# A change to a kernel

A Trainium2 kernel in raw Bass. Each change is traced through the code before it is run; then its result is given, and at the end why.

## The inputs

From the reference program:

~~~python
kernel_name = 'mk_gnn_resnorm_d4_gnn_r8_876eb9'
~~~

The reference program's inputs, by name, type and shape:

~~~text
x: float32 [12500, 64]
src: int32 [212500]
dst: int32 [212500]
edge_attr_3: float32 [212500, 3]
edge_attr_64: float32 [212500, 64]
edge_weight: float32 [212500]
edge_weight_n2: float32 [212500]
L0_gnn_W1: float32 [64, 64]
L0_gnn_b1: float32 [64]
L0_gnn_W2: float32 [64, 64]
L0_gnn_b2: float32 [64]
L1_gnn_W_fc: float32 [64, 64]
L1_gnn_W_fcr: float32 [64, 64]
L1_gnn_loop_W: float32 [64, 64]
L2_gnn_W: float32 [64, 64]
L2_gnn_b: float32 [64]
L2_gnn_deg_coeff: float32 [2]
L2_gnn_coeff_param: float32 [3]
L2_gnn_scale_param: float32 [1]
L3_gnn_Wd1: float32 [3, 64]
L3_gnn_bd1: float32 [64]
L3_gnn_g1: float32 [64]
L3_gnn_b1: float32 [64]
L3_gnn_Wd2: float32 [64, 64]
L3_gnn_bd2: float32 [64]
L3_gnn_g2: float32 [64]
L3_gnn_b2: float32 [64]
L3_gnn_W1: float32 [64, 64]
L3_gnn_W2: float32 [64, 64]
L3_gnn_W3: float32 [64, 64]
~~~

## The kernel

This version passes the check below. Parts that the changes do not touch are left out, as marked.

~~~python
import concourse.bass as bass
from concourse import mybir
from contextlib import ExitStack
F32 = mybir.dt.float32
I32 = mybir.dt.int32
BF16 = mybir.dt.bfloat16
U16 = mybir.dt.uint16
ALU = mybir.AluOpType
ACT = mybir.ActivationFunctionType
AX = mybir.AxisListType
P = 128
F = 64
# ... lines 13 to 17 left out
T = 64
TL = 26
NT = -(-E // (P * 2 * T)) * 2 * T
NCH = NT // T
EP = P * NT
# ... lines 23 to 29 left out
def gnn_resnorm(nc, x_in, src_0, dst_0, attr3_0, attr64_0, attr64T_0, w_0, w2_0, W, out):
    top = ExitStack()
    unique = [0]
    def alloc(ctx, name, shape, dt=F32):
        unique[0] += 1
        return ctx.enter_context(nc.sbuf_tensor(f"{name}_{unique[0]}", shape, dt))
# ... lines 36 to 39 left out
    def sem(name):
        unique[0] += 1
        phase_sems.append(nc.alloc_semaphore(name=f"{name}_{unique[0]}"))
# ... lines 43 to 80 left out
    keep = {o: keeps[:, n, :] for n, o in enumerate("ds")}
# ... lines 82 to 108 left out
    def constants():
# ... lines 110 to 118 left out
        with ExitStack() as c, nc.Block() as block:
            tp = ps(c, "wt_ps", [P, P])
            mean = alloc(c, "mean_d2", [P, 1])
# ... lines 122 to 264 left out
        def dve(self, dve, i, b):
            for k in range(T // KC):
                n = (i * 2 + b) * (T // KC) + k
                if not (isinstance(n, int) and n < 2):
                    dve.wait_ge(self.used, n - 1)
                for d, oh in self.oh[k % 2].items():
                    w = oh.shape[2]
                    v = self.dig[d][:, bass.ds(n * KC, KC)].unsqueeze(2).to_broadcast([P, KC, w])
                    u = self.iota[:, 0:w].unsqueeze(1).to_broadcast([P, KC, w])
                    t = dve.tensor_tensor(oh[:, :, :], v, u, ALU.is_equal)
                t.then_inc(self.ready, 1)
# ... lines 276 to 321 left out
        stored, back = sem("ptr_stored"), sem("ptr_back")
# ... lines 323 to 387 left out
    def sort_edges(first_row, key, second, third, fill=False):
# ... lines 389 to 397 left out
        with ExitStack() as c, nc.Block() as block:
# ... lines 399 to 403 left out
            if fill:
                rows_in = [sem(f"sort_rows{b}") for b in range(2)]
                tail_key, tail_end, tail_row, tail, filled, kept, fprep = (
# ... lines 407 to 422 left out
            idx = [alloc(c, f"sidx{b}", [P, T], I32) for b in range(2)]
# ... lines 424 to 433 left out
            def _(sp):
                def load(i, b):
# ... lines 436 to 440 left out
                    for h in range(2):
                        part = cols(spread, i * 2 + b)[:, h * T // 2:(h + 1) * T // 2, :]
                        sp.dma_start(part, zeros[:, :, :]).then_inc(zd, 16)
                def load_rows(i, b):
                    if not zero(i):
                        sp.wait_ge(moved[b], i * 16 * T)
                    sp.dma_start(recs[b][:, :, 0:F], cols(sums[0:EP, :], chunk(i * 2 + b))).then_inc(rows_in[b], 16)
# ... lines 448 to 464 left out
                sp.wait_ge(zd, 16 * (2 * NCH + 1))
            @block.gpsimd
            def _(pool):
# ... lines 468 to 474 left out
                if fill:
                    pool.iota(pos_i[:, :], pattern=[[1, NT]], base=0, channel_multiplier=NT).then_inc(fprep, 1)
                    pool.wait_ge(tail_key, 16)
                    pool.indirect_dma_start(elast[:, :], None, flat["end_d"].rearrange("(n a) -> n a", a=1),
                                            bass.IndirectOffsetOnAxis(ap=klast[:, 1:2], axis=0)).then_inc(tail_end, 16)
                    pool.wait_ge(tail_end, 16)
                    pool.indirect_dma_start(after[:, 0:F], None, sums,
                                            bass.IndirectOffsetOnAxis(ap=elast[:, 0:1], axis=0)).then_inc(tail_row, 16)
                def scatter(i, b):
# ... lines 484 to 486 left out
                    for j in range(T):
                        if j % (T // 4) == 0:
                            pool.wait_ge(idx_r, (i * 2 + b) * 4 + j // (T // 4) + 1)
                            pool.sem_inc(started, 1)
# ... lines 491 to 495 left out
                for b in range(2):
                    pool.wait_ge(moved[b], NCH // 2 * 16 * T)
            @block.scalar
            def _(act):
                def pack(i, b):
# ... lines 501 to 503 left out
                    for n in range(3):
# ... lines 505 to 507 left out
                        act.activation(d, s, ACT.Copy).then_inc(copied, 1)
                    act.wait_ge(copied, (i * 2 + b + 1) * 3)
                    act.sem_inc(packed, 1)
                def turned(ch, g, z):
# ... lines 512 to 514 left out
                    act.activation(ohT[z][:, :, :], pT[z][:, :, :], ACT.Copy).then_inc(tev, 1)
                def step(i, b):
                    ch = i * 2 + b
                    turned(ch, 0, 0)
                    for g in range(NGP):
                        if g + 1 < NGP:
                            turned(ch, g + 1, (g + 1) % 2)
                        for h in range(2):
                            act.wait_ge(placed, ch * NP2 + 2 * g + h + 2)
                            act.activation(place[:, :], pP[:, :], ACT.Copy).then_inc(pev, 1)
                        if g == (0 if zero(ch) else GF if fill else 3 * NGP // 4):
                            pack(i, b)
                act.wait_ge(placed, 1)
                act.activation(place[:, :], pP[:, :], ACT.Copy).then_inc(pev, 1)
                pairs(act, step)
            @block.vector
            def _(dve):
# ... lines 532 to 535 left out
                dve.sem_inc(const, 1)
# ... lines 537 to 567 left out
                def step(i, b, last=False):
# ... lines 569 to 572 left out
                    for g in range(NGP):
# ... lines 574 to 590 left out
                        if g % 4 == 3:
# ... lines 592 to 595 left out
                            dve.tensor_copy(idx[b][:, 16 * n:16 * n + 16], pos[:, 16 * n:16 * n + 16]).then_inc(idx_r, 1)
                    dve.wait_ge(idx_r, ch * 4 + 4)
                def fill_part(i, b, g):
                    ch = i * 2 + b
                    if g == GF:
                        dve.wait_ge(rows_in[b], i * 16 + 16)
                        dve.wait_ge(kept, ch + 1)
                        c0 = chunk(ch) * T
                        dve.tensor_copy(nxp[:, :], nx[:, bass.ds(c0, T)]).then_inc(fprep, 1)
                        dve.tensor_copy(ec[:, :], epos[:, bass.ds(c0, T)]).then_inc(fprep, 1)
# ... lines 606 to 611 left out
                    if g == FE - 1:
                        t.then_inc(tail, 1)
                        dve.wait_ge(tail, ch + 1)
                        dve.tensor_copy(after[:, :], recs[b][:, 0, 0:F + 1]).then_inc(kept, 1)
                        dve.sem_inc(filled, 1)
                if fill:
                    dve.wait_ge(fprep, 1)
                    dve.tensor_scalar(nx[:, :], share[:, :], 0.0, None, ALU.is_equal).then_inc(fprep, 1)
                    dve.scalar_tensor_tensor(epos[:, :], share[:, :], 0.0, pos_i[:, :], ALU.is_gt, ALU.mult).then_inc(fprep, 1)
# ... lines 621 to 669 left out
                def step(i, b):
                    ch = i * 2 + b
                    turn(ch, 0, b)
                    equal(ch, 0)
                    for g in range(NGP):
                        if g + 1 < NGP:
                            turn(ch, g + 1, b)
                        rows_of(ch, g, 0, b)
                        if g + 1 < NGP:
                            equal(ch, g + 1)
                        rows_of(ch, g, 1, b)
                pairs(pe, step)
    def edge_weights(c, block, free, src_c, dst_c, tiles):
# ... lines 683 to 686 left out
        def _(act):
            link = linker(act, "act")
            act.wait_ge(free, 1)
# ... lines 690 to 694 left out
            act.sem_inc(ax, 1)
# ... lines 696 to 699 left out
        def _(dve):
# ... lines 701 to 705 left out
            dve.sem_inc(ax, 1)
# ... lines 707 to 712 left out
            dve.sem_inc(pr, 1)
# ... lines 714 to 741 left out
    def masks(o, keys, c, block, pt, raw_in=None, src_c=None):
# ... lines 743 to 758 left out
        def _(dve):
# ... lines 760 to 762 left out
            kp = keep[o]
# ... lines 764 to 766 left out
            link(dve.tensor_reduce(out=m[:, :], in_=kp[:, :], op=ALU.min, axis=AX.X))
            link(dve.memset(ab[:, :], 0.0))
            link(dve.tensor_scalar(ab[:, :], ab[:, :], m[:, 0:1], None, ALU.add))
            dve.sem_inc(bc, 1)
# ... lines 771 to 777 left out
            link(dve.tensor_scalar(share[:, :], nx[:, :], -1.0, 1.0, ALU.mult, ALU.add))
            link(dve.tensor_tensor(share[:, :], share[:, :], cnt, ALU.mult))
            link(dve.tensor_scalar(nx[:, :], nx[:, :], NOROW, None, ALU.mult))
            link(dve.tensor_tensor(nx[:, :], nx[:, :], col[:, :], ALU.add))
            link(dve.tensor_reduce(out=m[:, :], in_=nx[:, :], op=ALU.min, axis=AX.X))
            link(dve.tensor_scalar(first_n[:, :], m[:, :], 1.0, None, ALU.add))
            link(dve.tensor_copy(rowf[:, :], rowb[:, :]))
            link(dve.tensor_tensor(m[:, :], m[:, :], rowf[:, :], ALU.add))
            link(dve.tensor_copy(end0[o][:, :], m[:, :]))
            dve.wait_ge(tr, 1)
            link(dve.tensor_copy(aT[o][:, :], pt))
            if src_c is not None:
                dve.sem_inc(done, 1)
                dve.wait_ge(raw_in, 32)
        @block.tensor
        def _(pe):
            pe.wait_ge(bc, 1)
            pe.transpose(pt, ab[:, :], ident[:, :]).then_inc(tr, 1)
# ... lines 796 to 802 stand in the diff
            pool.wait_ge(idx_in[b], (i + 1) * 16)
            pool.sem_inc(go, 1)
# ... lines 805 to 811 stand in the diff
        with eng.Fori(1, n // 2) as i:
            step(i, 0)
            step(i, 1)
    class Distances:
        def __init__(self, c, name, first, per, pa, gb, ss):
            S = lambda n: sem(f"dist_{name}_{n}")
            self.first, self.per = first * QUARTER, per
            self.a3_in, self.a3_T, self.a3_s, self.y1, self.y1_s = S("a3_in"), S("a3_T"), S("a3_s"), S("y1"), S("y1_s")
            self.sq, self.ln, self.ge, self.tr, self.ts, self.y2, self.y2_s = (S(n) for n in ("sq", "ln", "ge", "tr", "ts", "y2", "y2_s"))
            self.k, self.stored, self.var, self.sd = S("dve"), S("stored"), S("var"), S("sd")
            self.a3 = alloc(c, "a3", [P, P])
            self.a3T = alloc(c, "a3T", [F + 1, P])
            self.Y, self.SQ = alloc(c, "Y", [P, DW, F]), alloc(c, "SQ", [P, DW, F])
            self.yT = alloc(c, "yT", [P, 4, P])
            self.ss, self.gb, self.pa = ss, gb, pa
# ... lines 827 to 830 left out
        def start(self, dve):
            dve.memset(self.a3[:, :], 0.0).then_inc(self.k, 1)
            dve.memset(self.a3T[:, :], 1.0).then_inc(self.k, 1)
            for n, v in enumerate(("g1", "b1", "g2", "b2")):
                dve.tensor_copy(self.gb[:, n, :], dist_v[v][:, :]).then_inc(self.gb_in, 1)
            dve.wait_ge(self.gb_in, 4)
        def load(self, sp, i, b, k):
# ... lines 838 to 842 left out
            src = attr3_in.rearrange("(p t) f -> p (t f)", p=P)[:, bass.ds(ch * DW * 3 + self.first * 3, DW * 3)]
            sp.dma_start(self.a3[:, 0:DW * 3], src).then_inc(self.a3_in, 16)
        def store(self, sp, i, b, k):
            ch = (i * 2 + b) * self.per + k
            sp.wait_ge(self.ge, ch * 2 + 2)
            sp.dma_start(cols(dists, ch, DW, self.first), self.Y[:, :, :]).then_inc(self.stored, 16)
# ... lines 849 to 875 left out
        def act(self, act, i, b, k):
            self.act_first(act, i, b, k)
            self.act_second(act, i, b, k)
        def act_first(self, act, i, b, k):
            ch = (i * 2 + b) * self.per + k
            act.wait_ge(self.a3_T, ch + 1)
            act.activation(self.a3T[0:F, :], self.pa[0:F, :], ACT.Copy).then_inc(self.a3_s, 1)
# ... lines 883 to 886 left out
            act.activation(flat_(self.Y), flat_(self.p1), ACT.Copy).then_inc(self.y1_s, 1)
# ... lines 888 to 893 left out
            for g in range(2):
                act.wait_ge(self.tr, ch * 2 + g + 1)
                act.activation(self.yT[:, :, :], self.pt[:, :, :], ACT.Copy).then_inc(self.ts, 1)
                act.wait_ge(self.y2, ch * 2 + g + 1)
                act.activation(self.Y[:, 8 * g:8 * g + 8, :].rearrange("p a f -> p (a f)"),
                               self.p2[:, :, :].rearrange("p a f -> p (a f)"), ACT.Copy).then_inc(self.y2_s, 1)
# ... lines 900 to 907 left out
        def dve(self, dve, i, b, part, h):
            ch = (i * 2 + b) * self.per + part
            k = [ch * 12 + 6 * h + 2]
            def link(ins):
                ins.then_inc(self.k, 1)
                k[0] = k[0] + 1
                dve.wait_ge(self.k, k[0])
            Y, ss = self.Y, self.ss
            dve.wait_ge(self.sq, ch * 2 + h + 1)
            link(dve.reduce_sum(ss, self.SQ[:, :, :], axis=AX.X))
            link(dve.tensor_scalar(ss, ss, 1.0 / F, EPS, ALU.mult, ALU.add))
            dve.sem_inc(self.var, 1)
            dve.wait_ge(self.sd, ch * 2 + h + 1)
            link(dve.reciprocal(ss, ss))
            link(dve.tensor_tensor(Y[:, :, :], Y[:, :, :], ss.unsqueeze(2).to_broadcast([P, DW, F]), ALU.mult))
            for n, op in ((2 * h, ALU.mult), (2 * h + 1, ALU.add)):
                v = self.gb[:, n, :].unsqueeze(1).to_broadcast([P, DW, F])
                link(dve.tensor_tensor(Y[:, :, :], Y[:, :, :], v, op))
            dve.sem_inc(self.ln, 1)
# ... lines 927 to 940 left out
    def permute(name, table, to):
        w = table.shape[1]
        idx_in, rows_in, stored = ([sem(f"perm_{name}_{n}{b}") for b in range(2)] for n in ("idx", "rows", "out"))
        go = sem(f"perm_{name}_go")
        with ExitStack() as c, nc.Block() as block:
            idx = [alloc(c, f"idx{b}", [P, T], I32) for b in range(2)]
            rows = [alloc(c, f"rows{b}", [P, T, w]) for b in range(2)]
            @block.sync
            def _(sp):
                def step(i, b):
                    if not isinstance(i, int) or i:
                        sp.wait_ge(rows_in[b], i * 16 * T)
                    sp.dma_start(idx[b][:, :], cols(perm, i * 2 + b)).then_inc(idx_in[b], 16)
                    if not isinstance(i, int) or i or b:
                        store(*((i - 1, 1) if b == 0 else (i, 0)))
                def store(i, b):
                    sp.wait_ge(rows_in[b], (i + 1) * 16 * T)
                    sp.dma_start(cols(to, i * 2 + b), rows[b][:, :, :]).then_inc(stored[b], 16)
                pairs(sp, step)
                store(NCH // 2 - 1, 1)
                for b in range(2):
                    sp.wait_ge(stored[b], NCH // 2 * 16)
            @block.gpsimd
            def _(pool):
                gathers(pool, table, idx, rows, idx_in, rows_in, lambda e, i, b: e.wait_ge(stored[b], i * 16), go, T, NCH)
    @phase
    def turn_attr(table, to):
        W_ = TL // 2 * P
        side_in, stored = ([sem(f"turn_{n}{b}") for b in range(2)] for n in ("in", "out"))
        turned, copied = sem("turn_done"), sem("turn_copied")
        with ExitStack() as c, nc.Block() as block:
# ... lines 972 to 975 left out
            def _(sp):
                def store(ch, i, b):
                    sp.wait_ge(copied, ch + 1)
                    sp.dma_start(to[:, bass.ds(ch * W_, W_)], out_[b][:, :]).then_inc(stored[b], 16)
                def step(i, b):
                    ch = i * 2 + b
                    if not isinstance(i, int) or i:
                        sp.wait_ge(turned, ch - 1)
                    sp.dma_start(side[b][:, :, :], cols(table, ch, TL)).then_inc(side_in[b], 16)
                    if not isinstance(i, int) or i or b:
                        store(ch - 1, i, 1 - b)
# ... lines 987 to 992 left out
                def step(i, b):
                    pe.wait_ge(side_in[b], (i + 1) * 16)
                    if not isinstance(i, int) or i:
                        pe.wait_ge(copied, i * 2 + b - 1)
                    for h in range(TL // 2):
                        t = pe.transpose(pt[b][:, h, :], side[b][:, 2 * h:2 * h + 2, :].rearrange("p a f -> p (a f)"), ident[:, :])
                    t.then_inc(turned, 1)
                pairs(pe, step, NT // TL)
            @block.scalar
            def _(act):
                def step(i, b):
                    act.wait_ge(turned, i * 2 + b + 1)
                    if not isinstance(i, int) or i:
                        act.wait_ge(stored[b], i * 16)
                    act.activation(out_[b][:, :], pt[b][:, 0:TL // 2, :].rearrange("p h e -> p (h e)"), ACT.Copy).then_inc(copied, 1)
# ... lines 1008 to 1017 left out
        for name, table, to in (("w", w_0, w_in), ("w2", w2_0, w2_in)):
# ... lines 1019 to 1024 left out
    def sum_pass(name, o, idx_arr, table, to, last, first, per, mean=False, hist=None, beside=()):
        S = lambda n: [sem(f"{name}_{n}{b}") for b in range(2)]
        idx_in, rows_in, stored = S("idx"), S("rows"), S("stored")
        scanned, carried, go = sem(f"{name}_scanned"), sem(f"{name}_carried"), sem(f"{name}_go")
        shared, meant = sem(f"{name}_shared"), sem(f"{name}_meant")
        with ExitStack() as c, nc.Block() as block:
            idx = [alloc(c, f"idx{b}", [P, T], I32) for b in range(2)]
# ... lines 1032 to 1035 left out
            share_p = held[:, 896:896 + T].bitcast(F32)
            gb = gains[:, 0:2, :].rearrange("p a (b f) -> p (a b) f", f=F)
            dist = Distances(c, name, first, per, pa, gb, ss)
# ... lines 1039 to 1044 left out
            for part in beside:
                part(c, block, gains[0:F + 1, 3, :], cnt)
            @block.sync
            def _(sp):
                def load(i, b):
                    if not isinstance(i, int) or i:
                        sp.wait_ge(rows_in[b], i * 16 * T)
                    sp.dma_start(idx[b][:, :], cols(idx_arr, i * 2 + b)).then_inc(idx_in[b], 16)
                    if per == 1:
                        dist.load(sp, i, b, 0)
                def step(i, b):
                    load(i, b)
                    if not isinstance(i, int) or i or b:
                        bb, ii = (1, i - 1) if b == 0 else (0, i)
                        store(ii, bb)
                    if per == 2:
                        dist.load(sp, i, b, 0)
                def store(i, b):
                    if per == 2:
                        dist.load(sp, i, b, 1)
                        dist.store(sp, i, b, 0)
                    if mean:
                        sp.wait_ge(meant, i * 2 + b + 1)
                    else:
                        sp.wait_ge(scanned, i * 2 + b + 1)
                    sp.dma_start(cols(to[0:EP, :], i * 2 + b), rows[b][:, :, :]).then_inc(stored[b], 16)
                    dist.store(sp, i, b, per - 1)
                pairs(sp, step)
                store(NCH // 2 - 1, 1)
                for b in range(2):
                    sp.wait_ge(stored[b], NCH // 2 * 16)
                sp.wait_ge(dist.stored, NCH * per * 16)
            @block.gpsimd
            def _(pool):
                if cnt:
                    cnt.consts(pool)
                gathers(pool, table, idx, rows, idx_in, rows_in, lambda e, i, b: e.wait_ge(stored[b], i * 16), go, T, NCH)
            @block.tensor
            def _(pe):
                def step(i, b):
                    dist.pe_first(pe, i, b, 0)
                    if cnt:
                        cnt.pe(pe, i, b)
                    dist.pe_second(pe, i, b, 0)
                    if per == 2:
                        dist.pe_first(pe, i, b, 1)
                        dist.pe_second(pe, i, b, 1)
                if cnt:
                    cnt.pe_begin(pe)
                pairs(pe, step)
# ... lines 1095 to 1097 left out
            def _(act):
                def step(i, b):
                    for k in range(per):
                        dist.act(act, i, b, k)
                pairs(act, step)
            @block.vector
            def _(dve):
                dist.start(dve)
                dve.memset(last[:, :], 0.0).then_inc(carried, 1)
                def scan(i, b):
                    ch = i * 2 + b
                    dist.dve(dve, i, b, 0, 0)
                    if cnt:
                        cnt.dve(dve, i, b)
                    dve.wait_ge(rows_in[b], (i + 1) * 16 * T)
                    dve.wait_ge(carried, ch + 1)
                    k = keep_p[:, bass.ds(ch * T, T)]
# ... lines 1115 to 1117 left out
                    t.then_inc(scanned, 1)
                    dve.wait_ge(scanned, ch + 1)
                    dve.tensor_copy(last[:, 0:F], rows[b][:, T - 1, :]).then_inc(carried, 1)
                    if mean:
                        dve.tensor_copy(share_p, share[:, bass.ds(ch * T, T)]).then_inc(shared, 1)
                        dve.wait_ge(shared, ch + 1)
                        dve.wait_ge(carried, ch + 2)
                        w = share_p.unsqueeze(2).to_broadcast([P, T, F])
                        dve.tensor_tensor(rows[b][:, :, :], rows[b][:, :, :], w, ALU.mult).then_inc(meant, 1)
                    dist.dve(dve, i, b, 0, 1)
                    if per == 2:
                        dist.dve(dve, i, b, 1, 0)
                        dist.dve(dve, i, b, 1, 1)
                link = linker(dve, "dve")
                link(dve.tensor_copy(keep_b[:, :], keep[o][:, :]))
                link(dve.tensor_copy(held[:, 0:NT // 2], keep_b[:, :].bitcast(I32)))
                if cnt:
                    cnt.digits(dve, link)
                pairs(dve, scan)
                if cnt:
                    cnt.dve_end(dve, link)
                if mean:
                    dve.tensor_copy(last[:, F:F + 1], last_n[:, :]).then_inc(carried, 1)
    @phase
# ... lines 1142 to 1161 stand in the diff
                def step(i, b):
                    if not isinstance(i, int) or i:
                        sp.wait_ge(rows_in[b], i * 16 * T)
                    sp.dma_start(idx[b][:, :], cols(idx_arr, i * 2 + b)).then_inc(idx_in[b], 16)
                    dist.load(sp, i, b, 0)
                    if not isinstance(i, int) or i or b:
                        store(*((i - 1, 1) if b == 0 else (i, 0)))
                def store(i, b):
                    dist.store(sp, i, b, 0)
# ... lines 1171 to 1182 stand in the diff
                    dist.pe_first(pe, i, b, 0)
                    dist.pe_second(pe, i, b, 0)
                pairs(pe, step)
            @block.scalar
            def _(act):
                def step(i, b):
                    ch = i * 2 + b
                    first = isinstance(i, int) and i == 0 and b == 0
                    dist.act(act, i, b, 0)
                    if first:
                        act.wait_ge(begun, 2)
                    else:
                        act.wait_ge(scanned, ch)
                    k = keep[o][:, bass.ds(ch * T, T)].unsqueeze(1).to_broadcast([P, FM, T])
                    act.activation(mask[:, :, 1:TB], k, ACT.Copy).then_inc(masked, 1)
                    act.wait_ge(rows_in[b], (i + 1) * 16 * T)
                    act.wait_ge(carried, ch + 1)
                    if not first:
                        act.wait_ge(out_made, ch)
                    act.activation(FB[:, :, 1:TB], rows[b].rearrange("p t f -> p f t"), ACT.Copy).then_inc(taken, 1)
                    if not mean:
                        if not first:
# ... lines 1205 to 1211 stand in the diff
                dve.memset(mask[:, :, 0:1], 0.0).then_inc(begun, 1)
                dve.memset(last[:, :], 0.0).then_inc(begun, 1)
                dve.memset(FB[:, :, 0], 0.0).then_inc(carried, 1)
                def step(i, b):
                    ch = i * 2 + b
                    first = isinstance(i, int) and i == 0 and b == 0
                    dist.dve(dve, i, b, 0, 0)
                    dist.dve(dve, i, b, 0, 1)
                    if mean:
                        dve.tensor_copy(share_p, share[:, bass.ds(ch * T, T)]).then_inc(shared, 1)
                    dve.wait_ge(masked, ch + 1)
                    dve.wait_ge(taken, ch + 1)
                    dve.wait_ge(carried, ch + 1)
                    for f0, f1 in thirds:
                        x = FB_flat[:, f0 * TB:f1 * TB]
                        t = dve.tensor_tensor_scan(x, mask_flat[:, 0:(f1 - f0) * TB], x, 0.0, ALU.mult, ALU.add)
                    t.then_inc(scanned, 1)
                    dve.wait_ge(scanned, ch + 1)
                    dve.tensor_copy(FB[:, :, 0], FB[:, :, T]).then_inc(carried, 1)
                    if mean:
                        if not first:
                            dve.wait_ge(stored, ch * 16)
# ... lines 1234 to 1243 stand in the diff
    @phase
    def moved_pass(last):
        NB, NM = 3, len(MOVED)
        at = [sum(MOVED[:n]) for n in range(NM)]
        rows_in = [sem(f"moved_rows{b}") for b in range(NB)]
        stored = [sem(f"moved_sums{b}") for b in range(NB)]
        taken, made, keeps_made, keyed, scanned, carried, col_out = (
            sem(f"moved_{n}") for n in ("taken", "consts", "keeps", "last_key", "scanned", "carried", "columns"))
        ends_in, ends_out, all_in, all_out = (sem(f"moved_{n}") for n in ("end_keys", "end_keys_out", "kept", "kept_T"))
        with ExitStack() as c, nc.Block() as block:
            rows = [alloc(c, f"rows{b}", [P, max(MOVED), RW]) for b in range(NB)]
            key0 = alloc(c, "key0", [P, 1], I32)
            held = {n: alloc(c, f"col_{n}", [P, NT], I32) for n in ("edge", "dst", "base")}
            col, till = alloc(c, "col", [P, NT], I32), alloc(c, "till", [P, NT])
# ... lines 1258 to 1261 left out
            kp = keep["s"]
            part = lambda a, n: a.rearrange("(p t) f -> p t f", p=P)[:, at[n]:at[n] + MOVED[n], :]
            @block.sync
            def _(sp):
                def load(n):
                    b = n % NB
                    if n >= NB:
                        sp.wait_ge(taken, 3 * (n - NB + 1))
                        sp.wait_ge(stored[b], n // NB * 16)
                    sp.dma_start(rows[b][:, 0:MOVED[n], :], part(moved_rows[0:EP, :], n)).then_inc(rows_in[b], 16)
                def store(n):
                    sp.wait_ge(carried, n + 2)
                    sp.dma_start(part(moved_rows[0:EP, :], n), rows[n % NB][:, 0:MOVED[n], :]).then_inc(stored[n % NB], 16)
                for n in range(NB):
                    load(n)
                for n in range(NM - 1):
                    store(n)
                    if n + NB < NM:
                        load(n + NB)
                sp.wait_ge(taken, 3 * NM)
# ... lines 1282 to 1285 left out
                store(NM - 1)
# ... lines 1287 to 1290 left out
            def _(pool):
# ... lines 1292 to 1295 left out
                for n, base in enumerate((1, -1)):
# ... lines 1297 to 1307 left out
            def _(act):
                for n in range(NM):
                    act.wait_ge(rows_in[n % NB], (n // NB + 1) * 16)
                    for k, name in enumerate(("edge", "dst", "base")):
                        d, s_ = held[name][:, at[n]:at[n] + MOVED[n]], rows[n % NB][:, 0:MOVED[n], (F, F + 2, F + 3)[k]]
# ... lines 1313 to 1316 left out
                        act.activation(d, s_, ACT.Copy).then_inc(taken, 1)
            @block.vector
            def _(dve):
# ... lines 1320 to 1322 left out
                for n in range(NM):
                    w, b = MOVED[n], n % NB
                    k, kc = rows[b][:, 0:w, F + 1].bitcast(I32), kp[:, at[n]:at[n] + w]
                    dve.wait_ge(rows_in[b], (n // NB + 1) * 16)
# ... lines 1327 to 1333 left out
                    if n == NM - 1:
# ... lines 1335 to 1338 left out
                        dve.sem_inc(ends_in, 1)
# ... lines 1340 to 1343 left out
                    t.then_inc(scanned, 1)
                    dve.wait_ge(scanned, n + 1)
# ... lines 1346 to 1349 left out
                link(dve.tensor_reduce(out=m[:, 0:1], in_=kp[:, 1:NT], op=ALU.min, axis=AX.X))
# ... lines 1351 to 1353 left out
                dve.sem_inc(all_in, 1)
# ... lines 1355 to 1363 left out
    TS = 26
    @phase
    def softmax_flat(name, idx_arr, table, side_arr, last, lastmax):
        NC = NT // TS
        W_ = 2 * F
        TB, HB, HF, SL = TS + 2, (TS + 2) * F // 2, F // 2, 4
        S = lambda n: [sem(f"{name}_{n}{b}") for b in range(2)]
        q = lambda n: sem(f"{name}_{n}")
        idx_in, rows_in = S("idx"), S("rows")
        go, side_in, formed, edged, seen, maxed, dk, valued, weighed, summed, carried = (q(n) for n in (
            "go", "side_in", "logits", "edge_columns", "running_maxima", "maxed", "steps", "valued", "weighed", "summed",
            "carried"))
        kills, act_step, expd, faded, copied, mstored, sstored, begun = (q(n) for n in (
            "kills", "act_step", "exponents", "faded", "by_edge", "mstored", "sstored", "begun"))
        with ExitStack() as c, nc.Block() as block:
            idx = [alloc(c, f"idx{b}", [P, TS], I32) for b in range(2)]
# ... lines 1380 to 1397 left out
            def _(sp):
# ... lines 1399 to 1403 left out
                def load_indices(i, b):
                    if not isinstance(i, int) or i:
                        sp.wait_ge(rows_in[b], i * 16 * TS)
                    sp.dma_start(idx[b][:, :], cols(idx_arr, i * 2 + b, TS)).then_inc(idx_in[b], 16)
                def step(i, b, last_step=False):
                    ch = i * 2 + b
                    load_side(i, b)
                    if not last_step:
                        load_indices(*((i, 1) if b == 0 else (i + 1, 0)))
                    if not isinstance(i, int) or i or b:
                        store(ch - 1)
                def store(ch):
                    sp.wait_ge(maxed, (ch + 1) * 2)
                    sp.dma_start(cols(maxes, ch, TS), M[:, :, :]).then_inc(mstored, 16)
                    sp.wait_ge(copied, (ch + 1) * 2)
                    sp.dma_start(cols(sums2[0:EP, :], ch, TS), DN[:, :, :]).then_inc(sstored, 16)
# ... lines 1420 to 1431 left out
            def _(pool):
                gathers(pool, table, idx, rows, idx_in, rows_in,
                        lambda e, i, b: e.wait_ge(valued, (i * 2 + b - 1) * 2), go, TS, NC)
            @block.scalar
            def _(act):
                def kill(ch):
                    k = neg[:, bass.ds(ch * TS, TS)].unsqueeze(1).to_broadcast([P, F, TS])
                    act.activation(kx[:, :, 1:TS + 1], k, ACT.Copy).then_inc(kills, 1)
                def fades(i, b, last_step=False):
# ... lines 1441 to 1454 left out
                    for s_ in range(2):
                        act.wait_ge(summed, ch * 2 + 2)
                        act.activation(DN[:, :, s_ * F:(s_ + 1) * F], by_edge(PV[:, s_, :, 1:TS + 1]), ACT.Copy).then_inc(copied, 1)
                act.wait_ge(begun, 4)
# ... lines 1459 to 1467 left out
            def _(dve):
                dve.memset(Hp[:, 0:1], -2 * BIG).then_inc(begun, 1)
                dve.memset(kx[:, :, 0:1], 0.0).then_inc(begun, 1)
                dve.memset(kx[:, :, TS + 1:TB], -2 * BIG).then_inc(begun, 1)
                dve.memset(PV[:, :, :, :], 0.0).then_inc(begun, 1)
                dve.memset(H_upto[:, :, TS], -BIG).then_inc(carried, 1)
                dve.wait_ge(begun, 4)
                def step(i, b):
# ... lines 1476 to 1485 left out
                    dve.wait_ge(rows_in[b], (i + 1) * 16 * TS)
# ... lines 1487 to 1529 left out
    def softmax_made(name, idx_arr, table, last, lastmax):
        NC = NT // TL
        TB, HB = TL + 2, (TL + 2) * F
        S = lambda n: [sem(f"{name}_{n}{b}") for b in range(2)]
        q = lambda n: sem(f"{name}_{n}")
        every_in, picked, rows_in, side_in = q("every_in"), q("picked"), S("rows"), S("side")
        go, formed, edged, seen, maxed, dk, valued, weighed, summed, carried = (q(n) for n in (
            "go", "logits", "edge_columns", "running_maxima", "maxed", "steps", "valued", "weighed", "summed", "carried"))
        kills, act_step, expd, faded, copied, mstored, sstored, begun = (q(n) for n in (
            "kills", "act_step", "exponents", "faded", "by_edge", "mstored", "sstored", "begun"))
        product, W2 = q("product"), TL // 2 * P
        with ExitStack() as c, nc.Block() as block:
            idx = [alloc(c, f"idx{b}", [P, TL], I32) for b in range(2)]
# ... lines 1543 to 1559 left out
            def _(sp):
                def load(i, b):
                    ch = i * 2 + b
                    def attr(array):
                        if not isinstance(i, int) or i:
                            sp.wait_ge(product, ch - 1)
                        sp.dma_start(attr_T[b].rearrange("p h e -> p (h e)"), array[:, bass.ds(ch * W2, W2)]).then_inc(side_in[b], 16)
# ... lines 1567 to 1571 left out
                def store(ch):
                    sp.wait_ge(maxed, ch + 1)
                    sp.dma_start(cols(maxes, ch, TL), M[:, :, :]).then_inc(mstored, 16)
                    sp.wait_ge(copied, (ch + 1) * 2)
                    sp.dma_start(cols(sums2[0:EP, :], ch, TL), DN[:, :, :]).then_inc(sstored, 16)
# ... lines 1577 to 1589 left out
            def _(pool):
                def gather(i, b):
# ... lines 1592 to 1601 left out
                def step(i, b):
                    pe.wait_ge(side_in[b], (i + 1) * 16)
                    if not isinstance(i, int) or i or b:
                        pe.wait_ge(formed, i * 2 + b)
                    for h in range(TL // 2):
                        t = pe.matmul(lg[:, h, :], attr_T[b][:, h, :], bd["fcr"][:, :], start=True, stop=True)
                    t.then_inc(product, 1)
# ... lines 1609 to 1634 left out
                def step(ch, b):
                    fades(ch, b)
                    kill(ch + 1)
                    back(ch)
# ... lines 1639 to 1703 left out
    def carry(name, o, src, last, lastmax, mean=False):
        FC = F + 1 if mean else F
        W_ = src.shape[1]
# ... lines 1707 to 1807 left out
    def node_phase(name, math, fetch=None, norm=False, weights=(), source=None, loop=None, vectors=(), stores=(),
# ... lines 1809 to 1811 left out
        used, vec_in, ready, turned, lhs, prod, evac, fin, stored = (q(n) for n in (
            "rows_used", "vectors", "ready", "turned", "lhs", "product", "product_out", "finished", "stored"))
# ... lines 1814 to 1818 left out
        with ExitStack() as c, nc.Block() as block:
            W_ = fetch[2] if fetch else 0
# ... lines 1821 to 1887 left out
            def _(dve):
# ... lines 1889 to 1905 left out
                for g in range(NG):
# ... lines 1907 to 1916 left out
                    if norm:
                        x = X[:, g * G:(g + 1) * G, :]
                        mean, v = small[0], small[1]
# ... lines 1920 to 2008 left out
    def similarity_pass(last):
        W_, TB, FM = F + 1, T + 1, 22
        runs = lambda w: [(f, min(f + FM, w)) for f in range(0, w, FM)]
        S = lambda n: [sem(f"L2_{n}{b}") for b in range(2)]
        q = lambda n: sem(f"L2_{n}")
        idx_in, rows_in, base_in_ = S("idx"), S("rows"), S("base")
        go, begun, own_in, taken, masked, filled, own_kept, steps, msg, scanned, carried, out_made, stored = (q(n) for n in (
            "go", "begun", "own_in", "taken", "masked", "filled", "own_kept", "steps", "msg", "scanned", "carried", "out_made",
            "stored"))
        with ExitStack() as c, nc.Block() as block:
            idx = [alloc(c, f"idx{b}", [P, T], I32) for b in range(2)]
# ... lines 2020 to 2023 left out
            UB, MB = alloc(c, "UB", [P, W_, TB]), alloc(c, "MB", [P, F, TB])
# ... lines 2025 to 2028 left out
            UB_flat, MB_flat, mask_flat = (t.rearrange("p f t -> p (f t)") for t in (UB, MB, mask))
            by_edge = lambda t: t.rearrange("p f t -> p t f")
            dist = Distances(c, "L2", 3, 1, pa, gains, ss)
            @block.sync
            def _(sp):
# ... lines 2034 to 2037 left out
                def step(i, b, last=False):
                    ch = i * 2 + b
                    if not isinstance(i, int) or i:
                        sp.wait_ge(msg, ch - 1)
                    if not last:
                        load_indices(*((i, 1) if b == 0 else (i + 1, 0)))
                    sp.dma_start(base[b][:, :], cols(sbase, ch)).then_inc(base_in_[b], 16)
                    if not isinstance(i, int) or i or b:
                        sp.wait_ge(taken, ch)
                    sp.dma_start(own[:, :, :], cols(spread, ch)).then_inc(own_in, 16)
                    dist.load(sp, i, b, 0)
                    if not isinstance(i, int) or i or b:
                        store(*((i - 1, 1) if b == 0 else (i, 0)))
                def store(i, b):
                    sp.wait_ge(out_made, i * 2 + b + 1)
                    sp.dma_start(cols(sums_s[0:EP, :], i * 2 + b), tmp[:, :, :]).then_inc(stored, 16)
                    dist.store(sp, i, b, 0)
# ... lines 2055 to 2070 left out
                def step(i, b):
                    dist.pe_first(pe, i, b, 0)
                    dist.pe_second(pe, i, b, 0)
# ... lines 2074 to 2092 left out
                def step(i, b, last=False):
                    ch = i * 2 + b
                    dist.act_first(act, i, b, 0)
                    if not last:
                        take(ch + 1)
                        flags(ch + 1)
                    back(ch)
                    dist.act_second(act, i, b, 0)
# ... lines 2101 to 2179 left out
    share = alloc(convs, "share", [P, NT])
    with ExitStack() as c:
        last = alloc(c, "last", [P, F + 1])
# ... lines 2183 to 2189 left out
        last = alloc(c, "last", [P, F])
# ... lines 2191 to 2200 left out
        last = alloc(c, "last", [P, F + 1])
# ... lines 2202 to 2220 left out
        last, lastmax = alloc(c1, "last", [P, 2 * F]), alloc(c1, "lastmax", [P, F])
# ... lines 2222 to 2257 left out
        last, lastmax = alloc(c, "last", [P, 2 * F]), alloc(c, "lastmax", [P, F])
# ... lines 2259 to 2298 left out
~~~

## The check

Each version is built for the chip and then run in the instruction-level simulator with its race detector on. The run must end, and the outputs must be finite and agree with the reference within bounds. A version can fail by a data race, a semaphore race, a deadlock, NaN or inf, wrong values, a read of memory that it has not written, or a refusal by the build. The simulator fills memory that was never written with NaN and refuses most reads of bytes that still belong to an earlier tile. The race detector takes semaphore waits and drains, with what follows from them, as order. Queue order serves between TensorE's matmuls and transposes, except in the row-tile case below; on another engine it does not order a compute instruction's write after an earlier compute instruction's read, whatever the distance. It also counts as data races, when nothing orders them, two engines on one PSUM bank and 32-partition quadrant, reads included; two matmuls from different row tiles of one tiling mode into one bank and quadrant; and two Pool instructions in which different Q7 cores both read or both write the same 16 partitions, the cores being counted from each operand's start partition. A wait on an engine's compute instruction covers its earlier compute instructions. Most reads of SBUF or PSUM bytes last written under another tensor's name are refused, padding included.

## Change 1, to the kernel above

~~~diff
--- before.py
+++ after.py
@@ -796,7 +796,7 @@
         if src_c is not None:
             edge_weights(c, block, done, src_c[:, :], k[1][:, :], [k[0][:, :].bitcast(F32), nx[:, :],
                                                                   col[:, :].bitcast(F32), k[2][:, :].bitcast(F32)])
-    def gathers(pool, table, idx, rows, idx_in, rows_in, free, go, w, n):
+    def gathers(pool, table, idx, rows, idx_in, rows_in, free, go, w, n, tail=(), tail_in=()):
         def gather(i, b):
             if not isinstance(i, int) or i:
                 free(pool, i, b)
@@ -805,7 +805,26 @@
             for j in range(w):
                 pool.indirect_dma_start(rows[b][:, j, :], None, table,
                                         bass.IndirectOffsetOnAxis(ap=idx[b][:, j:j + 1], axis=0)).then_inc(rows_in[b], 16)
-        pairs(pool, gather, n)
+        def closing(i, b):
+            free(pool, i, b)
+            pool.wait_ge(idx_in[b], (i + 1) * 16)
+            pool.sem_inc(go, 1)
+            for k, (c0, c1) in enumerate(tail):
+                for j in range(c0, c1):
+                    pool.indirect_dma_start(rows[b][:, j, :], None, table,
+                                            bass.IndirectOffsetOnAxis(ap=idx[b][:, j:j + 1], axis=0)).then_inc(tail_in[k], 16)
+        if tail:
+            all_but_last(pool, gather, n)
+            closing(n // 2 - 1, 1)
+        else:
+            pairs(pool, gather, n)
+    def all_but_last(eng, step, n=NCH):
+        step(0, 0)
+        step(0, 1)
+        with eng.Fori(1, n // 2 - 1) as i:
+            step(i, 0)
+            step(i, 1)
+        step(n // 2 - 1, 0)
     def pairs(eng, step, n=NCH):
         step(0, 0)
         step(0, 1)
@@ -1142,20 +1161,31 @@
     def sum_flat(name, o, idx_arr, table, to, last, first, mean=False):
         TB, FM = T + 1, 22
         thirds = [(f, min(f + FM, F)) for f in range(0, F, FM)]
+        LC, LI, TAIL = NCH - 1, NCH // 2 - 1, ((0, 48), (48, T))
         S = lambda n: [sem(f"{name}_{n}{b}") for b in range(2)]
         q = lambda n: sem(f"{name}_{n}")
         idx_in, rows_in = S("idx"), S("rows")
+        tail_in = [q(f"closing_rows{n}") for n in range(len(TAIL))]
         go, begun, masked, taken, scanned, carried, shared, out_made, stored = (q(n) for n in (
             "go", "begun", "masked", "taken", "scanned", "carried", "shared", "out_made", "stored"))
         with ExitStack() as c, nc.Block() as block:
             idx = [alloc(c, f"idx{b}", [P, T], I32) for b in range(2)]
             rows = [alloc(c, f"rows{b}", [P, T, F]) for b in range(2)]
-            FB, OUT = alloc(c, "FB", [P, F, TB]), alloc(c, "OUT", [P, T, F])
+            FB_all, OUT = alloc(c, "FB", [P, F * (TB + 1)]), alloc(c, "OUT", [P, T, F])
+            FB = FB_all[:, 0:F * TB].rearrange("p (f t) -> p f t", t=TB)
             mask, pa, gains = ps(c, "mask", [P, FM, TB]), ps(c, "pa", [P, P]), ps(c, "gains", [P, 4, F])
             small = ps(c, "small", [P, DW + T])
             ss, share_p = small[:, 0:DW], small[:, DW:DW + T]
             FB_flat, mask_flat = FB.rearrange("p f t -> p (f t)"), mask.rearrange("p f t -> p (f t)")
             sums_by_edge = FB[:, :, 1:TB].rearrange("p f t -> p t f")
+            tails, tail_masks, at = [], [], 0
+            for c0, c1 in TAIL:
+                w = c1 - c0 + 1
+                tails.append(FB_all[:, at:at + F * w])
+                tail_masks.append(mask_flat[:, 0:FM * w])
+                at += F * w
+            tail_of = lambda n: tails[n].rearrange("p (f t) -> p f t", f=F)
+            tail_mask = lambda n: tail_masks[n].rearrange("p (f t) -> p f t", f=FM)
             dist = Distances(c, name, first, 1, pa, gains, ss)
             @block.sync
             def _(sp):
@@ -1171,12 +1201,16 @@
                     sp.wait_ge(out_made, i * 2 + b + 1)
                     sp.dma_start(cols(to[0:EP, :], i * 2 + b), OUT[:, :, :]).then_inc(stored, 16)
                 pairs(sp, step)
-                store(NCH // 2 - 1, 1)
-                sp.wait_ge(stored, NCH * 16)
+                dist.store(sp, LI, 1, 0)
+                for n, (c0, c1) in enumerate(TAIL):
+                    sp.wait_ge(out_made, LC + n + 1)
+                    part = to[0:EP, :].rearrange("(p t) f -> p t f", p=P)[:, LC * T + c0:LC * T + c1, :]
+                    sp.dma_start(part, OUT[:, c0:c1, :]).then_inc(stored, 16)
+                sp.wait_ge(stored, (LC + len(TAIL)) * 16)
                 sp.wait_ge(dist.stored, NCH * 16)
             @block.gpsimd
             def _(pool):
-                gathers(pool, table, idx, rows, idx_in, rows_in, lambda e, i, b: e.wait_ge(taken, i * 2 + b - 1), go, T, NCH)
+                gathers(pool, table, idx, rows, idx_in, rows_in, lambda e, i, b: e.wait_ge(taken, i * 2 + b - 1), go, T, NCH, TAIL, tail_in)
             @block.tensor
             def _(pe):
                 def step(i, b):
@@ -1205,7 +1239,26 @@
                             act.wait_ge(stored, ch * 16)
                         act.wait_ge(scanned, ch + 1)
                         act.activation(OUT[:, :, :], sums_by_edge, ACT.Copy).then_inc(out_made, 1)
-                pairs(act, step)
+                def closing():
+                    dist.act(act, LI, 1, 0)
+                    for n, (c0, c1) in enumerate(TAIL):
+                        w = c1 - c0
+                        act.wait_ge(begun, 3 + n)
+                        k = keep[o][:, LC * T + c0:LC * T + c1].unsqueeze(1).to_broadcast([P, FM, w])
+                        act.activation(tail_mask(n)[:, :, 1:w + 1], k, ACT.Copy).then_inc(masked, 1)
+                        act.wait_ge(tail_in[n], 16 * w)
+                        if n == 0:
+                            act.wait_ge(carried, LC + 2)
+                            act.wait_ge(out_made, LC)
+                        act.activation(tail_of(n)[:, :, 1:w + 1], rows[1][:, c0:c1, :].rearrange("p t f -> p f t"),
+                                       ACT.Copy).then_inc(taken, 1)
+                        if not mean:
+                            act.wait_ge(stored, LC * 16)
+                            act.wait_ge(scanned, LC + n + 1)
+                            act.activation(OUT[:, c0:c1, :], tail_of(n)[:, :, 1:w + 1].rearrange("p f t -> p t f"),
+                                           ACT.Copy).then_inc(out_made, 1)
+                all_but_last(act, step)
+                closing()
             @block.vector
             def _(dve):
                 dist.start(dve)
@@ -1234,10 +1287,39 @@
                         dve.wait_ge(shared, ch + 1)
                         w = share_p.unsqueeze(2).to_broadcast([P, T, F])
                         dve.tensor_tensor(OUT[:, :, :], sums_by_edge, w, ALU.mult).then_inc(out_made, 1)
-                pairs(dve, step)
-                dve.wait_ge(carried, NCH + 1)
-                dve.wait_ge(begun, 2)
-                dve.tensor_copy(last[:, 0:F], FB[:, :, T]).then_inc(carried, 1)
+                def closing():
+                    dist.dve(dve, LI, 1, 0, 0)
+                    dist.dve(dve, LI, 1, 0, 1)
+                    if mean:
+                        dve.tensor_copy(share_p, share[:, LC * T:LC * T + T]).then_inc(shared, 1)
+                    dve.wait_ge(begun, 2)
+                    dve.wait_ge(carried, LC + 1)
+                    dve.tensor_copy(last[:, 0:F], FB[:, :, 0]).then_inc(carried, 1)
+                    for n, (c0, c1) in enumerate(TAIL):
+                        w = c1 - c0
+                        dve.memset(tail_mask(n)[:, :, 0:1], 0.0).then_inc(begun, 1)
+                        dve.wait_ge(carried, LC + 2 * n + 2)
+                        if n == 0 and not mean:
+                            dve.wait_ge(out_made, LC)
+                        dve.tensor_copy(tail_of(n)[:, :, 0], last[:, 0:F]).then_inc(carried, 1)
+                        dve.wait_ge(masked, LC + n + 1)
+                        dve.wait_ge(taken, LC + n + 1)
+                        dve.wait_ge(carried, LC + 2 * n + 3)
+                        for f0, f1 in thirds:
+                            x = tails[n][:, f0 * (w + 1):f1 * (w + 1)]
+                            t = dve.tensor_tensor_scan(x, tail_masks[n][:, 0:(f1 - f0) * (w + 1)], x, 0.0, ALU.mult, ALU.add)
+                        t.then_inc(scanned, 1)
+                        dve.wait_ge(scanned, LC + n + 1)
+                        dve.tensor_copy(last[:, 0:F], tail_of(n)[:, :, w]).then_inc(carried, 1)
+                        if mean:
+                            dve.wait_ge(stored, LC * 16)
+                            dve.wait_ge(shared, NCH)
+                            wt = share_p[:, c0:c1].unsqueeze(2).to_broadcast([P, w, F])
+                            dve.tensor_tensor(OUT[:, c0:c1, :], tail_of(n)[:, :, 1:w + 1].rearrange("p f t -> p t f"), wt,
+                                              ALU.mult).then_inc(out_made, 1)
+                all_but_last(dve, step)
+                closing()
+                dve.wait_ge(carried, LC + 2 + 2 * len(TAIL))
                 if mean:
                     dve.tensor_copy(last[:, F:F + 1], last_n[:, :]).then_inc(carried, 1)
     MOVED = (64,) + (P,) * 12 + (64,)
~~~

### Trace

1. Hunks in order.
- `gathers` takes `tail` and `tail_in`. A `closing` gathers the last chunk in column groups with separate semaphores, and `all_but_last` runs every step except the last.
- `sum_flat` setup: `LC`, `LI`, `TAIL = ((0, 48), (48, T))`, two semaphores `closing_rows0/1`, `FB` becomes a view of `FB_all` [P, F*(TB+1)], and views `tails` and `tail_masks` are added.
- Sync: the last store is split in two, and the total on `stored` changes.
- Pool: `TAIL, tail_in` are passed.
- Scalar: `closing` touches mask (PSUM), tails, `rows[1]`, OUT, and `begun`, `masked`, `taken`, `out_made`.
- Vector: `closing` touches `last`, mask column 0, tail column 0, scans, and OUT if `mean`.

2. Sizes. `MOVED` sums to 64 + 12*128 + 64 = 1664, which is NT, so NCH = 26, LC = 25, LI = 12. `all_but_last` does (0,0), (0,1), i = 1..11 with both b, then (12,0): chunks 0..24. `closing` is chunk 25. Nothing is skipped or doubled.

3. Shapes. TB = 65, so FB uses 4160 elements of 4224. Tail 0 has w+1 = 49: 64*49 = 3136, range 0:3136. Tail 1 has 17: 1088, range 3136:4224. They are disjoint and end exactly at the allocation. Tail masks are 22*49 = 1078 and 22*17 = 374 elements of 1430, both from 0. Every rearrange divides. The thirds 22, 22, 20 fit the mask. SBUF grows by 256 bytes per partition; the total cannot be formed from the printed lines.

4. Pool. `free(pool, 12, 1)` waits `taken` >= 24. `rows[1]` was last read by chunk 23, whose `taken` is the 24th. `idx_in[1]` >= 208 is the thirteenth load, and sync still runs all 26 steps. Its step (12,1) waits `rows_in[1]` >= 12*16*T, exactly what i = 0..11 deliver. Does anyone wait for a thirteenth share of `rows_in[1]`? Only the old scalar step 25 did, and it is replaced by `tail_in[n]` >= 16*w = 768 and 256, matching 48 and 16 gathers. Each full count needs all of its own gathers, so no partial count passes.

5. `carried`. The start gives 1 and chunks 0..24 bring it to 26 = LC+1. Vector waits for 26 and copies `last` from `FB[:, :, 0]`, which holds chunk 24's last column: 27. n=0: wait 27, write tail column 0 (28), wait 28, scan, copy `last` (29). n=1: wait 29, write column 0 (30), wait 30, scan, copy (31). The final wait is LC+2+4 = 31. All counts agree. Each rewrite of `last` comes after a wait covering its previous read (28, then 30), and `begun` >= 2 covers the first memset.

6. Are FB's old readers finished before the tail layout overwrites it? Without `mean`, the scalar OUT copy of chunk 24 is the reader; vector waits `out_made` >= 25 before column 0, and scalar also waits 25 before writing. With `mean` the reader is vector's own `tensor_tensor`. Queue order would not order a later vector write against that read, so a wait is needed. `dve.wait_ge(carried, LC + 2)` waits on a later vector instruction and covers it. Scalar has `out_made` >= LC. The copy of `FB[:, :, 0]` into `last` is covered for scalar by `carried` >= LC+2.

7. Scalar writes tail columns 1..w while vector may be writing column 0. Do they meet? The elements are disjoint, at f*49 against f*49+1 onward, and the same for 17. The unchanged step has the same interleaving: scalar reads columns 1:TB while vector writes `FB[:, :, 0]`. Scalar fills tail 1 only after `begun` >= 4, when vector's work on tail 0 is done; 3136: and :3136 do not overlap, and the old readers there were closed in step 6.

8. Mask in PSUM. Vector's memset (`begun` 3) follows its waits on `masked` and `scanned` 25, so scalar's mask write and vector's scans are complete. Scalar writes the mask only after `begun` >= 3. For n=1 the memset follows `masked` 26 and `scanned` 26, and scalar's next write needs `begun` >= 4. So no scan or memset meets a scalar mask write in one bank. In the `mean` form vector reads `share_p` before memset 4, so scalar's second mask write comes later still. The allocator `ps` is left out; `pa`, `gains` and `small` keep their positions.

9. Values. Tail mask column 0 is 0.0, so each row restarts from tail column 0, the carry. Column 1 multiplies it by keep[LC*T+c0]. Between parts the carry is tail 0's column 48, read after `scanned` 26. The part boundary is therefore transparent. All 49 and 17 columns are written before the scans, including bytes 4160:4224 of `FB_all`, all under one tensor name. `taken` and `masked` are waited at 26 and 27, where scalar brings them.

10. OUT and `stored`. Chunk 24's store brings `stored` to 400 = LC*16, and the writer of OUT waits for that. For n=1 the same threshold is waited while part 0's DMA may be incrementing. Can that DMA meet the wait in place of others? No: the same engine already passed 400 before it made `out_made` 26, and only then is the DMA issued. Part 0 reads OUT[0:48] while part 1 writes OUT[48:64], disjoint. The last wait, 27*16 = 432, is the exact total of both DMAs. DRAM rows are LC*T+c0 = 1600..1648 and 1648..1664 of each partition's 1664. `dist.store(sp, LI, 1, 0)` keeps the piece the old `store` held.

11. `shared`. The closing copy makes it 26 = NCH, and vector waits NCH before multiplying. The previous read of `share_p` is covered by the linked waits inside `dist.dve`.

12. Deadlock? Scalar finishes `dist.act` for chunk 25 paired with both vector halves as before, then waits `begun` 3, which vector issues needing only its own `carried`. Vector then waits `out_made` 25, finished in chunk 24. Scalar's `scanned` 26 precedes `begun` 4, and vector reaches that memset without anything from scalar's second trip. Sync's closing `dist.store` needs vector's, scalar's and TensorE's distance work of chunk 25. No cycle.

13. Operand legality. Pool touches only SBUF and DRAM. Scalar and vector write the PSUM mask declared by `ps`, as the original forms do. The new patterns have at most three dimensions. Two more semaphores are small against the 256 on the core, of which some are reserved, though the total is not printed.

14. Weighing. No fault was found. The riskiest new access is the re-laid tail over FB in the `mean` form, closed by `dve.wait_ge(carried, LC + 2)` and scalar's `act.wait_ge(out_made, LC)`. What remains is the unseen space total and helpers. The forecast is a pass.

Verdict before the run: it passes the check (chance of passing: 86 in 100).

### Result

The version passed the check. It also gave the right result on a Trainium2 chip.

## Why change 1 passed

A near version failed with a semaphore race:

~~~text
SemaphoreRace: Activation (I-23954) waits for semaphore $103 conv1d_rows1_550 >= 13056, which can be met by Pool (I-23382) (incremented it to 12304), Pool (I-23385) (incremented it to 12320), Pool (I-23388) (incremented it to 12336), Pool (I-23391) (incremented it to 12352), Pool (I-23394) (incremented it to 12368), Pool (I-23397) (incremented it to 12384), Pool (I-23400) (incremented it to 12400), Pool (I-23403) (incremented it to 12416), Pool (I-23406) (incremented it to 12432), Pool (I-23409) (incremented it to 12448), Pool (I-23412) (incremented it to 12464), Pool (I-23415) (incremented it to 12480), Pool (I-23418) (incremented it to 12496), Pool (I-23421) (incremented it to 12512), Pool [cut]
~~~

From that version to this one:

~~~diff
--- before.py
+++ after.py
@@ -797,5 +797,5 @@
             edge_weights(c, block, done, src_c[:, :], k[1][:, :], [k[0][:, :].bitcast(F32), nx[:, :],
                                                                   col[:, :].bitcast(F32), k[2][:, :].bitcast(F32)])
-    def gathers(pool, table, idx, rows, idx_in, rows_in, free, go, w, n):
+    def gathers(pool, table, idx, rows, idx_in, rows_in, free, go, w, n, tail=(), tail_in=()):
         def gather(i, b):
             if not isinstance(i, int) or i:
@@ -806,5 +806,17 @@
                 pool.indirect_dma_start(rows[b][:, j, :], None, table,
                                         bass.IndirectOffsetOnAxis(ap=idx[b][:, j:j + 1], axis=0)).then_inc(rows_in[b], 16)
-        pairs(pool, gather, n)
+        def closing(i, b):
+            free(pool, i, b)
+            pool.wait_ge(idx_in[b], (i + 1) * 16)
+            pool.sem_inc(go, 1)
+            for k, (c0, c1) in enumerate(tail):
+                for j in range(c0, c1):
+                    pool.indirect_dma_start(rows[b][:, j, :], None, table,
+                                            bass.IndirectOffsetOnAxis(ap=idx[b][:, j:j + 1], axis=0)).then_inc(tail_in[k], 16)
+        if tail:
+            all_but_last(pool, gather, n)
+            closing(n // 2 - 1, 1)
+        else:
+            pairs(pool, gather, n)
     def all_but_last(eng, step, n=NCH):
         step(0, 0)
@@ -1154,4 +1166,5 @@
         q = lambda n: sem(f"{name}_{n}")
         idx_in, rows_in = S("idx"), S("rows")
+        tail_in = [q(f"closing_rows{n}") for n in range(len(TAIL))]
         go, begun, masked, taken, scanned, carried, shared, out_made, stored = (q(n) for n in (
             "go", "begun", "masked", "taken", "scanned", "carried", "shared", "out_made", "stored"))
@@ -1198,5 +1211,5 @@
             @block.gpsimd
             def _(pool):
-                gathers(pool, table, idx, rows, idx_in, rows_in, lambda e, i, b: e.wait_ge(taken, i * 2 + b - 1), go, T, NCH)
+                gathers(pool, table, idx, rows, idx_in, rows_in, lambda e, i, b: e.wait_ge(taken, i * 2 + b - 1), go, T, NCH, TAIL, tail_in)
             @block.tensor
             def _(pe):
@@ -1234,5 +1247,5 @@
                         k = keep[o][:, LC * T + c0:LC * T + c1].unsqueeze(1).to_broadcast([P, FM, w])
                         act.activation(tail_mask(n)[:, :, 1:w + 1], k, ACT.Copy).then_inc(masked, 1)
-                        act.wait_ge(rows_in[1], LI * 16 * T + 16 * c1)
+                        act.wait_ge(tail_in[n], 16 * w)
                         if n == 0:
                             act.wait_ge(carried, LC + 2)
~~~

The riskiest point is the scalar engine starting on the first 48 columns of the last chunk while Pool is still gathering the other 16. Each group has its own semaphore: 48 gathers bring `tail_in[0]` to 768, 16 bring `tail_in[1]` to 256, and `act.wait_ge(tail_in[n], 16 * w)` asks for exactly those totals. So each wait needs every gather of its group.

The near version waited on the shared semaphore, `act.wait_ge(rows_in[1], LI * 16 * T + 16 * c1)`: 12*1024 + 768 = 13056. The whole chunk takes that semaphore to 13312, so increments from the last 16 gathers could stand in for missing ones of the first 48. The message names exactly this wait, `>= 13056`, and lists Pool instructions that can meet it.

The DMA page of the Trainium skill says that a queue does not order a DMA's reads or writes after an earlier DMA's writes and that a partial count does not tell which bytes have landed. The message applies the same rule. Whether the near version reads stale rows on a chip was not run.

The relaid `FB_all` holds too. `dve.wait_ge(carried, LC + 2 * n + 2)`, the scalar wait `act.wait_ge(carried, LC + 2)` and the waits on `out_made` for `LC` finish the old readers before tail bytes are written.

The trace in hindsight. The forecast was right. Step 4 decided it: full counts 768 and 256 on separate semaphores, "so no partial count passes". That is the very difference from the near version.

Steps 6 and 14 quote "`dve.wait_ge(carried, LC + 2)`"; the vector line is `dve.wait_ge(carried, LC + 2 * n + 2)`, equal to 27 at n = 0, and the form with `LC + 2` is the scalar's. The argument stands. Step 9 calls 4160:4224 of `FB_all` bytes; they are elements, as step 3 has it, and the point about them holds. These counts recompute: `carried` 31, `stored` 432, `idx_in[1]` 208, tails 3136 and 1088.

Steps 3, 8 and 13 leaned on left-out allocations. The pass settles the SBUF space and the semaphore total, and shows no PSUM conflict in the simulator.

To carry over. When a change lets a consumer start on part of a batch of DMAs, check that its wait equals the full total of every DMA that can by then have incremented that semaphore, leaving out those ordered after the increments it counts; a threshold inside a larger batch in flight does not name which DMAs have landed.
